# A change to a kernel

A Trainium2 kernel in Tile for eight cores. Each change is traced through the code before it is run; then its result is given, and at the end why.

## The inputs

From the reference program:

~~~python
kernel_name = 'mk_flamingo_gated_d1_seqx_r4_d23034'
~~~

The reference program's inputs, by name, type and shape, before any split over the cores:

~~~text
x: bfloat16 [32, 128, 256]
ctx_1024: bfloat16 [32, 128, 256]
g_xattn: bfloat16 [1]
g_ffn: bfloat16 [1]
L0_xattn_Wi: bfloat16 [256, 256]
L0_xattn_bi: bfloat16 [256]
L0_xattn_Wg: bfloat16 [256, 256]
L0_xattn_bg: bfloat16 [256]
L0_xattn_A: bfloat16 [256, 256]
L0_xattn_Bm: bfloat16 [256, 256]
L0_xattn_Wo: bfloat16 [256, 256]
L0_xattn_bo: bfloat16 [256]
L0_xattn_decay: bfloat16 [1, 16, 1]
L0_ffn_w_shared_in: bfloat16 [256, 512]
L0_ffn_w_shared_out: bfloat16 [256, 256]
L0_ffn_w1_shared: bfloat16 [256, 512]
L0_ffn_w2: bfloat16 [8, 256, 256]
L0_ffn_w_gate: bfloat16 [256, 8]
L0_ffn_gate_bias: bfloat16 [8]
~~~

## The kernel

This version passes the check below.

~~~python
import contextlib
from concourse import mybir
import concourse.bass as bass
dt = mybir.dt
ACT = mybir.ActivationFunctionType
OP = mybir.AluOpType
BF, F32, F16 = dt.bfloat16, dt.float32, dt.float16
NR = 4
TW = 32
SWEEPS = [22, 12, 8, 7]
def input_shard_spec():
    b8 = (("core_a", "core_b", "hbm"), None, None)
    return {"x": b8, "ctx_1024": b8}
def kernel(tc, ins, outs):
    nc = tc.nc
    out = outs[0]
    with contextlib.ExitStack() as es:
        cp = es.enter_context(tc.tile_pool(name="cp", bufs=1))
        wp = es.enter_context(tc.tile_pool(name="wp", bufs=2))
        psz = es.enter_context(tc.tile_pool(name="psz", bufs=3, space=bass.MemoryType.PSUM))
        psm = es.enter_context(tc.tile_pool(name="psm", bufs=3, space=bass.MemoryType.PSUM))
        psa = es.enter_context(tc.tile_pool(name="psa", bufs=2, space=bass.MemoryType.PSUM))
        def psum(shape, dtype=F32, pool=psm, tag="mm"):
            return pool.tile(shape, dtype, tag=tag, name=tag)
        x_d, c_d = ins["x"], ins["ctx_1024"]
        xt, ct = [], []
        for c in range(NR):
            xt.append(cp.tile([128, 256], BF, name=f"xt{c}"))
            ct.append(cp.tile([128, 256], BF, name=f"ct{c}"))
        def load_tok(eng, dst, src, c):
            eng.dma_start(out=dst[:], in_=src[:, TW * c:TW * (c + 1), :].rearrange("b t d -> t b d"))
        def load_w(eng, name, dst, key, n):
            eng.dma_start(out=dst[:], in_=ins[key][:, :].rearrange("(k p) n -> p k n", p=128))
        wn = {}
        for key in ("Wi", "Wg", "A", "Bm", "Wo"):
            wn[key] = cp.tile([128, 2, 256], BF, name="n" + key)
        wsi = cp.tile([128, 2, 512], BF, name="wsi")
        w1 = cp.tile([128, 2, 512], BF, name="w1")
        wso = cp.tile([128, 2, 256], BF, name="wso")
        w2 = cp.tile([128, 2, 8, 256], BF, name="w2")
        wgt = cp.tile([128, 2, 8], BF, name="wgt")
        bias = cp.tile([128, 3, 256], BF, name="bias")
        gbias = cp.tile([128, 8], BF, name="gbias")
        dec = cp.tile([128, 2], BF, name="dec")
        g2 = cp.tile([128, 2], BF, name="g2")
        nc.gpsimd.memset(bias[:], 0.0)
        nc.gpsimd.memset(gbias[:], 0.0)
        load_tok(nc.sync, ct[0], c_d, 0)
        load_tok(nc.scalar, xt[0], x_d, 0)
        load_w(nc.gpsimd, "Wi", wn["Wi"], "L0_xattn_Wi", 256)
        dsrc = ins["L0_xattn_decay"]
        for k in range(2):
            nc.sync.dma_start(
                out=dec[:, k:k + 1],
                in_=dsrc[0, 8 * k:8 * k + 8, 0:1].unsqueeze(1).broadcast_to([8, 16, 1]))
        load_w(nc.gpsimd, "Wg", wn["Wg"], "L0_xattn_Wg", 256)
        for i, key in enumerate(("L0_xattn_bi", "L0_xattn_bg", "L0_xattn_bo")):
            nc.sync.dma_start(out=bias[0:1, i, :], in_=ins[key][:].unsqueeze(0))
        load_w(nc.scalar, "A", wn["A"], "L0_xattn_A", 256)
        load_w(nc.gpsimd, "Bm", wn["Bm"], "L0_xattn_Bm", 256)
        for c in range(1, NR):
            load_tok(nc.sync, ct[c], c_d, c)
            load_tok(nc.gpsimd, xt[c], x_d, c)
        load_w(nc.sync, "Wo", wn["Wo"], "L0_xattn_Wo", 256)
        nc.sync.dma_start(out=gbias[0:1, :], in_=ins["L0_ffn_gate_bias"][:].unsqueeze(0))
        nc.sync.dma_start(out=g2[:, 0:1], in_=ins["g_xattn"][:].unsqueeze(0).broadcast_to([128, 1]))
        nc.sync.dma_start(out=g2[:, 1:2], in_=ins["g_ffn"][:].unsqueeze(0).broadcast_to([128, 1]))
        load_w(nc.sync, "wsi", wsi, "L0_ffn_w_shared_in", 512)
        load_w(nc.sync, "w1", w1, "L0_ffn_w1_shared", 512)
        load_w(nc.sync, "wgt", wgt, "L0_ffn_w_gate", 8)
        load_w(nc.sync, "wso", wso, "L0_ffn_w_shared_out", 256)
        for k in range(2):
            nc.sync.dma_start(
                out=w2[:, k, :, :],
                in_=ins["L0_ffn_w2"][:, 128 * k:128 * k + 128, :].rearrange("e p c -> p e c"))
        idf = cp.tile([128, 128], F32, name="idf")
        idb = cp.tile([128, 128], BF, name="idb")
        idh = cp.tile([128, 128], F16, name="idh")
        nc.gpsimd.memset(idf[:], 0.0)
        nc.gpsimd.affine_select(out=idf[:], in_=idf[:], compare_op=OP.not_equal, fill=1.0, base=0,
                                pattern=[[-1, 128]], channel_multiplier=1)
        nc.vector.tensor_copy(idb[:], idf[:])
        nc.vector.tensor_copy(idh[:], idf[:])
        onesr = cp.tile([128, 128], BF, name="onesr")
        nc.vector.memset(onesr[:], 0.0)
        nc.vector.memset(onesr[0:1, :], 1.0)
        mhalf = cp.tile([128, 1], F32, name="mhalf")
        nc.vector.memset(mhalf[:], -0.5)
        iot = cp.tile([128, 8], F32, name="iot")
        nc.gpsimd.iota(iot[:], pattern=[[1, 8]], base=0, channel_multiplier=0,
                       allow_small_or_imprecise_dtypes=True)
        sel = cp.tile([128, 8, 128], BF, name="sel")
        nc.vector.tensor_copy(sel[:], idf[:, 0:8].unsqueeze(2).broadcast_to([128, 8, 128]))
        wpad = [cp.tile([128, 128], BF, name=f"wpad{i}") for i in range(2)]
        for w in wpad:
            nc.gpsimd.memset(w[:], 0.0)
        decf = cp.tile([128, 2], F32, name="decf")
        nc.vector.tensor_copy(decf[:], dec[:])
        D0 = cp.tile([128, 2, 4, TW], F32, name="D0")
        for k in range(2):
            nc.vector.tensor_copy(D0[:, k, :, :].rearrange("p b t -> p (b t)"),
                                  decf[:, k:k + 1].broadcast_to([128, 4 * TW]))
        nc.vector.memset(D0[:, :, :, 0:1], 0.0)
        tg = cp.tile([128, 2], F32, name="tg")
        nc.scalar.activation(tg[:], g2[:], ACT.Tanh)
        WT = {}
        def make_wt(key, scale, eng):
            p = psum([128, 2, 256], BF)
            for ec in range(2):
                for dc in range(2):
                    nc.tensor.transpose(p[:, dc, 128 * ec:128 * ec + 128],
                                        wn[key][:, ec, 128 * dc:128 * dc + 128], idb[:])
            t = cp.tile([128, 2, 256], BF, name="T" + key)
            if eng is nc.scalar:
                nc.scalar.activation(t[:], p[:], ACT.Copy, scale=scale)
            elif scale == 1.0:
                nc.vector.tensor_copy(t[:], p[:])
            else:
                nc.vector.tensor_scalar(t[:], p[:], scale, None, OP.mult)
            WT[key] = t
        rprev = [None]
        G = cp.tile([128, 2, 512], F16, name="G")
        Phi = cp.tile([128, 2, 512], BF, name="Phi")
        Plo = cp.tile([128, 2, 512], BF, name="Plo")
        u = cp.tile([128, 2, 516], BF, name="u")
        nc.vector.memset(u[:, :, 0:4], 0.0)
        def layernorm_stats(src, nm):
            st = wp.tile([128, 6], F32, name="bst")
            nc.vector.bn_stats(st[:], src)
            mv = wp.tile([128, 2], F32, name="bmv")
            nc.vector.bn_aggr(mv[:], st[:])
            rs = wp.tile([128, 1], F32, name="brs")
            nc.gpsimd.tensor_scalar(rs[:], mv[:, 1:2], 1e-5, None, OP.add)
            nc.gpsimd.tensor_tensor(rs[:], rs[:], mhalf[:], OP.pow)
            return mv, rs
        def head(c):
            pc = psum([128, 2, 128], BF)
            for k in range(2):
                nc.tensor.transpose(pc[:, k, :], ct[c][:, 128 * k:128 * k + 128], idb[:])
            kv = wp.tile([128, 2, 4, TW], F32, name="kv")
            for k in range(2):
                nc.scalar.activation(kv[:, k, :, :].rearrange("p b t -> p t b"),
                                     pc[:, k, :].rearrange("p (t b) -> p t b", b=4), ACT.Square)
            if c > 0:
                for k in range(2):
                    nc.vector.scalar_tensor_tensor(
                        kv[:, k, :, 0:1], rprev[0][:, k, :, TW - 1:TW], decf[:, k:k + 1],
                        kv[:, k, :, 0:1], OP.mult, OP.add)
            r = wp.tile([128, 2, 4, TW], F32, name="r")
            nc.vector.tensor_tensor_scan(r[:].rearrange("p k b t -> p (k b t)"),
                                         D0[:].rearrange("p k b t -> p (k b t)"),
                                         kv[:].rearrange("p k b t -> p (k b t)"), 0.0, OP.mult, OP.add)
            rprev[0] = r
            mv, rs = layernorm_stats(xt[c][:], "q")
            q = wp.tile([128, 256], F32, name="q")
            nc.vector.tensor_scalar(q[:], xt[c][:], mv[:, 0:1], rs[:], OP.subtract, OP.mult)
            pq = psum([128, 2, 128])
            for k in range(2):
                nc.tensor.transpose(pq[:, k, :], q[:, 128 * k:128 * k + 128], idf[:])
            ret = wp.tile([128, 2, 128], F32, name="ret")
            for k in range(2):
                nc.vector.tensor_tensor(ret[:, k, :].rearrange("p (t b) -> p t b", b=4),
                                        pq[:, k, :].rearrange("p (t b) -> p t b", b=4),
                                        r[:, k, :, :].rearrange("p b t -> p t b"), OP.mult)
            rh = wp.tile([128, 2, 128], BF, name="rh")
            rl = wp.tile([128, 2, 128], BF, name="rl")
            nc.scalar.copy(rh[:], ret[:])
            nc.vector.tensor_tensor(rl[:], ret[:], rh[:], OP.subtract)
            def mmul(p, terms, b=None):
                for m in range(2):
                    seq = [(W[:, k, 128 * m:128 * m + 128], X[:, k, :]) for X, W in terms for k in range(2)]
                    if b is not None:
                        seq = [(bias[:, b, 128 * m:128 * m + 128], onesr[:])] + seq
                    for i, (l, rr) in enumerate(seq):
                        nc.tensor.matmul(p[:, m, :], l, rr, start=(i == 0), stop=(i == len(seq) - 1))
            pin = psum([128, 2, 128])
            mmul(pin, [(rh, WT["Wi"]), (rl, WT["Wi"])], 0)
            ih = wp.tile([128, 2, 128], BF, name="ih")
            il = wp.tile([128, 2, 128], BF, name="il")
            nc.scalar.copy(ih[:], pin[:])
            nc.vector.tensor_tensor(il[:], pin[:], ih[:], OP.subtract)
            pg = psum([128, 2, 128])
            mmul(pg, [(ih, WT["Wg"]), (il, WT["Wg"])], 1)
            th = wp.tile([128, 2, 128], F32, name="th")
            nc.scalar.activation(th[:], pg[:], ACT.Tanh, scale=0.5)
            cc = wp.tile([128, 2, 128], F32, name="cc")
            nc.vector.scalar_tensor_tensor(cc[:], th[:], 1.0, pin[:], OP.subtract, OP.mult, reverse0=True)
            nc.vector.tensor_scalar(G[:, :, 128 * c:128 * c + 128], th[:], 1.0, None, OP.add)
            ch = wp.tile([128, 2, 128], BF, name="ch")
            cl = wp.tile([128, 2, 128], BF, name="cl")
            nc.scalar.copy(ch[:], cc[:])
            nc.vector.tensor_tensor(cl[:], cc[:], ch[:], OP.subtract)
            pp = psum([128, 2, 128])
            mmul(pp, [(ih, WT["Bm"]), (il, WT["Bm"]), (ch, WT["A"]), (cl, WT["A"])])
            w = slice(128 * c, 128 * c + 128)
            nc.scalar.copy(Phi[:, :, w], pp[:])
            nc.vector.tensor_tensor(Plo[:, :, w], pp[:], Phi[:, :, w], OP.subtract)
            s = wp.tile([128, 2, 128], F16, name="s0")
            nc.scalar.activation(s[:], pp[:], ACT.Tanh)
            return s
        def emit_u(c, s, a, dst=None):
            lo, hi = 128 * c + 4 * a + 4, 128 * c + 128 + 4
            last = c == NR - 1
            if last:
                hi -= 4
            n = hi - lo
            for m in range(2):
                nc.vector.tensor_tensor(u[:, m, lo:hi], G_sh(m, lo, hi), s[:, m, 4 * a:4 * a + n], OP.mult)
        def G_sh(m, lo, hi):
            return G[:, m, lo:hi]
        def sweep(c, i, final):
            a = 0
            lo = 128 * c + 4 * a
            n = 128 - 4 * a
            z = psz.tile([128, 2, 128], F32, tag="z", name="z")
            nc.tensor.matmul(z[:, :, :], idb[:], Phi[:, :, lo:lo + n], start=True, stop=False, skip_group_check=True)
            nc.tensor.matmul(z[:, :, :], idb[:], Plo[:, :, lo:lo + n], start=False, stop=False, skip_group_check=True)
            if final:
                s = cp.tile([128, 2, 128], F16, name=f"sf{c}")
            else:
                s = wp.tile([128, 2, 128], F16, name=f"s{min(c,1)}")
            for m in range(2):
                for k in range(2):
                    nc.tensor.matmul(z[:, m, :], WT["A"][:, k, 128 * m:128 * m + 128], u[:, k, lo:lo + n],
                                     start=False, stop=True, skip_group_check=True)
                nc.scalar.activation(s[:, m, :], z[:, m, :], ACT.Tanh)
            return s, a
        fin = [None] * NR
        def tail(c, s):
            po = psum([128, 256], F32, psa, "acc")
            nc.tensor.matmul(po[:], onesr[:], bias[:, 2, :], start=True, stop=False)
            for k in range(2):
                nc.tensor.matmul(po[:], s[:, k, :], WT["Wo"][:, k, :], start=False, stop=(k == 1))
            y = wp.tile([128, 256], F32, name="y")
            nc.vector.scalar_tensor_tensor(y[:], po[:], tg[:, 0:1], xt[c][:], OP.mult, OP.add)
            mv, rs = layernorm_stats(y[:], "h")
            h = wp.tile([128, 256], F16, name="h")
            nc.vector.tensor_scalar(h[:], y[:], mv[:, 0:1], rs[:], OP.subtract, OP.mult)
            ph = psum([128, 2, 128], F16)
            for k in range(2):
                nc.tensor.transpose(ph[:, k, :], h[:, 128 * k:128 * k + 128], idh[:])
            hT = wp.tile([128, 2, 128], F16, name="hT")
            nc.scalar.copy(hT[:], ph[:])
            pl = psum([128, 8], F32, psa, "acc")
            nc.tensor.matmul(pl[:], onesr[:], gbias[:], start=True, stop=False)
            for k in range(2):
                nc.tensor.matmul(pl[:], hT[:, k, :], wgt[:, k, :], start=False, stop=(k == 1))
            lg = wp.tile([128, 8], F32, name="lg")
            nc.vector.tensor_copy(lg[:], pl[:])
            top = wp.tile([128, 8], F32, name="top")
            nc.vector.max(top[:], lg[:])
            idx = wp.tile([128, 8], dt.uint32, name="idx")
            nc.vector.max_index(idx[:], top[:], lg[:])
            idxf = wp.tile([128, 2], F32, name="idxf")
            nc.vector.tensor_copy(idxf[:], idx[:, 0:2])
            nm = wp.tile([128, 1], F32, name="nm")
            nc.vector.tensor_scalar(nm[:], top[:, 0:1], -1.0, None, OP.mult)
            ex = wp.tile([128, 8], F32, name="ex")
            sm = wp.tile([128, 1], F32, name="sm")
            nc.scalar.activation(ex[:], lg[:], ACT.Exp, bias=nm[:], accum_out=sm[:])
            rsm = wp.tile([128, 1], F32, name="rsm")
            nc.vector.reciprocal(rsm[:], sm[:])
            mk = wp.tile([128, 8], F32, name="mk")
            nc.vector.tensor_scalar(mk[:], iot[:], idxf[:, 0:1], 0.5, OP.is_equal, OP.mult)
            mk2 = wp.tile([128, 8], F32, name="mk2")
            nc.vector.tensor_scalar(mk2[:], iot[:], idxf[:, 1:2], 0.5, OP.is_equal, OP.mult)
            nc.vector.tensor_tensor(mk[:], mk[:], mk2[:], OP.add)
            wpd = wpad[c % 2]
            nc.vector.scalar_tensor_tensor(wpd[:, 0:8], ex[:], rsm[:], mk[:], OP.mult, OP.mult)
            pw = psum([128, 128], BF)
            nc.tensor.transpose(pw[:], wpd[:], idb[:])
            wT = wp.tile([128, 128], BF, name="wT")
            nc.scalar.copy(wT[:], pw[:])
            wb = wp.tile([128, 8, 128], BF, name="wb")
            for hf in range(2):
                pb = psum([128, 4, 128])
                for e in range(4):
                    nc.tensor.matmul(pb[:, e, :], sel[:, 4 * hf + e, :], wT[:], start=True, stop=True)
                nc.scalar.copy(wb[:, 4 * hf:4 * hf + 4, :], pb[:])
            hid = []
            for j, W in enumerate((wsi, w1)):
                pj = psum([128, 4, 128])
                for f in range(4):
                    for k in range(2):
                        nc.tensor.matmul(pj[:, f, :], W[:, k, 128 * f:128 * f + 128], hT[:, k, :],
                                         start=(k == 0), stop=(k == 1))
                t = wp.tile([128, 2, 128], F32, name=f"t{j}")
                nc.scalar.activation(t[:], pj[:, 0:2, :], ACT.Tanh, scale=0.5)
                t1 = wp.tile([128, 2, 128], F32, name=f"ta{j}")
                nc.vector.scalar_tensor_tensor(t1[:], t[:], 1.0, pj[:, 0:2, :], OP.add, OP.mult)
                hd = wp.tile([128, 2, 128], BF, name=f"hd{j}")
                nc.vector.scalar_tensor_tensor(hd[:], t1[:], 0.5 if j == 0 else 1.0, pj[:, 2:4, :],
                                               OP.mult, OP.mult)
                hid.append(hd)
            hw = wp.tile([128, 2, 8, 128], BF, name="hw")
            for k in range(2):
                nc.vector.tensor_tensor(hw[:, k, :, :], wb[:],
                                        hid[1][:, k, :].unsqueeze(1).broadcast_to([128, 8, 128]), OP.mult)
            pf = psum([128, 256], F32, psa, "acc")
            for k in range(2):
                nc.tensor.matmul(pf[:], hid[0][:, k, :], wso[:, k, :], start=(k == 0), stop=False)
            for e in range(8):
                for k in range(2):
                    nc.tensor.matmul(pf[:], hw[:, k, e, :], w2[:, k, e, :], start=False,
                                     stop=(e == 7 and k == 1))
            o = cp.tile([128, 256], BF, name=f"o{c}")
            nc.vector.scalar_tensor_tensor(o[:], pf[:], tg[:, 1:2], y[:], OP.mult, OP.add)
            every = cp.tile([128, 8, 256], BF, name=f"ev{c}")
            with tc.collective(replica_groups=[list(range(8))], shared_outs=[every[:]], sems=1) as cc:
                cc.remote_dma_broadcast_einops(every[:], o[:], remote_sem=cc.sems[0], repeat="R p f -> S p R f")
                cc.wait_inc(cc.sems[0], 16, acquire=[every[:]])
            for q in range(8):
                eng = nc.sync if q % 2 else nc.scalar
                eng.dma_start(
                    out=out[4 * q:4 * q + 4, TW * c:TW * c + TW, :].rearrange("b t d -> t b d"),
                    in_=every[:, q, :])
        make_wt("Wi", 1.0, nc.scalar)
        make_wt("Wg", 1.0, nc.vector)
        make_wt("A", 0.5, nc.scalar)
        make_wt("Bm", 1.0, nc.vector)
        svals = []
        for c in range(NR):
            svals.append(head(c))
        make_wt("Wo", 1.0, nc.scalar)
        for c in range(NR):
            emit_u(c, svals[c], 0)
        sfin = [None] * NR
        for i in range(max(SWEEPS)):
            for c in range(NR):
                if i < SWEEPS[c]:
                    final = i == SWEEPS[c] - 1
                    s, a = sweep(c, i, final)
                    if final:
                        sfin[c] = s
                    emit_u(c, s, a)
        for c in reversed(range(NR)):
            tail(c, sfin[c])
~~~

## The check

Each version is built for the chip and then run in the instruction-level simulator with its race detector on. The run must end, and the outputs must be finite and agree with the reference within bounds. A version can fail by a data race, a semaphore race, a deadlock, NaN or inf, wrong values, a read of memory that it has not written, or a refusal by the build. The simulator fills memory that was never written with NaN and refuses most reads of bytes that still belong to an earlier tile. Tile gives a tile its slot at its first write; tiles of one tag take their slots in the order in which the code first writes them, while other ready work may be reordered; a deadlock over slots is found when the kernel is built.

## Change 1, to the kernel above

~~~diff
--- before.py
+++ after.py
@@ -4,10 +4,11 @@
 dt = mybir.dt
 ACT = mybir.ActivationFunctionType
 OP = mybir.AluOpType
+AX = mybir.AxisListType
 BF, F32, F16 = dt.bfloat16, dt.float32, dt.float16
 NR = 4
 TW = 32
-SWEEPS = [22, 12, 8, 7]
+SWEEPS = [8, 5, 4, 3]
 def input_shard_spec():
     b8 = (("core_a", "core_b", "hbm"), None, None)
     return {"x": b8, "ctx_1024": b8}
@@ -17,83 +18,81 @@
     with contextlib.ExitStack() as es:
         cp = es.enter_context(tc.tile_pool(name="cp", bufs=1))
         wp = es.enter_context(tc.tile_pool(name="wp", bufs=2))
-        psz = es.enter_context(tc.tile_pool(name="psz", bufs=3, space=bass.MemoryType.PSUM))
+        psz = es.enter_context(tc.tile_pool(name="psz", bufs=1, space=bass.MemoryType.PSUM))
         psm = es.enter_context(tc.tile_pool(name="psm", bufs=3, space=bass.MemoryType.PSUM))
         psa = es.enter_context(tc.tile_pool(name="psa", bufs=2, space=bass.MemoryType.PSUM))
         def psum(shape, dtype=F32, pool=psm, tag="mm"):
             return pool.tile(shape, dtype, tag=tag, name=tag)
         x_d, c_d = ins["x"], ins["ctx_1024"]
-        xt, ct = [], []
-        for c in range(NR):
-            xt.append(cp.tile([128, 256], BF, name=f"xt{c}"))
-            ct.append(cp.tile([128, 256], BF, name=f"ct{c}"))
-        def load_tok(eng, dst, src, c):
-            eng.dma_start(out=dst[:], in_=src[:, TW * c:TW * (c + 1), :].rearrange("b t d -> t b d"))
-        def load_w(eng, name, dst, key, n):
-            eng.dma_start(out=dst[:], in_=ins[key][:, :].rearrange("(k p) n -> p k n", p=128))
-        wn = {}
-        for key in ("Wi", "Wg", "A", "Bm", "Wo"):
-            wn[key] = cp.tile([128, 2, 256], BF, name="n" + key)
+        xt = [cp.tile([128, 256], BF, name=f"xt{c}") for c in range(NR)]
+        ct = [cp.tile([128, 256], BF, name=f"ct{c}") for c in range(NR)]
+        wn = {k: cp.tile([128, 2, 256], BF, name="n" + k) for k in ("Wi", "Wg", "A", "Bm", "Wo")}
         wsi = cp.tile([128, 2, 512], BF, name="wsi")
         w1 = cp.tile([128, 2, 512], BF, name="w1")
         wso = cp.tile([128, 2, 256], BF, name="wso")
         w2 = cp.tile([128, 2, 8, 256], BF, name="w2")
         wgt = cp.tile([128, 2, 8], BF, name="wgt")
-        bias = cp.tile([128, 3, 256], BF, name="bias")
-        gbias = cp.tile([128, 8], BF, name="gbias")
+        wgh = cp.tile([128, 2, 8], BF, name="wgh")
+        bias = cp.tile([1, 3, 256], BF, name="bias")
+        bos = cp.tile([1, 256], F16, name="bos")
+        gbias = cp.tile([1, 8], BF, name="gbias")
+        gbh = cp.tile([1, 8], BF, name="gbh")
         dec = cp.tile([128, 2], BF, name="dec")
         g2 = cp.tile([128, 2], BF, name="g2")
-        nc.gpsimd.memset(bias[:], 0.0)
-        nc.gpsimd.memset(gbias[:], 0.0)
+        idf = cp.tile([128, 128], F32, name="idf")
+        idb = cp.tile([128, 128], BF, name="idb")
+        idh = cp.tile([128, 128], F16, name="idh")
+        zw = cp.tile([128, 512], BF, name="zw")
+        onesr = cp.tile([1, 128], BF, name="onesr")
+        onesh = cp.tile([1, 128], F16, name="onesh")
+        iot = cp.tile([128, 2, 8], dt.uint32, name="iot")
+        act0 = cp.tile([128, 1], F32, name="act0")
+        mhalf = cp.tile([128, 1], F32, name="mhalf")
+        nc.vector.memset(act0[:], 0.0)
+        nc.vector.memset(zw[:], 0.0)
+        nc.gpsimd.memset(idf[:], 0.0)
+        nc.gpsimd.affine_select(out=idf[:], in_=idf[:], compare_op=OP.not_equal, fill=1.0, base=0,
+                                pattern=[[-1, 128]], channel_multiplier=1)
+        nc.vector.tensor_copy(idb[:], idf[:])
+        nc.vector.tensor_copy(idh[:], idf[:])
+        nc.vector.memset(onesr[:], 1.0)
+        nc.vector.memset(onesh[:], 1.0)
+        nc.vector.memset(mhalf[:], -0.5)
+        junk = cp.tile([128, 1], F32, name="junk")
+        nc.scalar.activation(junk[:], act0[:], ACT.Silu)
+        def load_tok(eng, dst, src, c):
+            eng.dma_start(out=dst[:], in_=src[:, TW * c:TW * (c + 1), :].rearrange("b t d -> t b d"))
+        def load_w(eng, dst, key, n):
+            eng.dma_start(out=dst[:], in_=ins[key][:, :].rearrange("(k p) n -> p k n", p=128))
         load_tok(nc.sync, ct[0], c_d, 0)
         load_tok(nc.scalar, xt[0], x_d, 0)
-        load_w(nc.gpsimd, "Wi", wn["Wi"], "L0_xattn_Wi", 256)
         dsrc = ins["L0_xattn_decay"]
         for k in range(2):
             nc.sync.dma_start(
                 out=dec[:, k:k + 1],
                 in_=dsrc[0, 8 * k:8 * k + 8, 0:1].unsqueeze(1).broadcast_to([8, 16, 1]))
-        load_w(nc.gpsimd, "Wg", wn["Wg"], "L0_xattn_Wg", 256)
-        for i, key in enumerate(("L0_xattn_bi", "L0_xattn_bg", "L0_xattn_bo")):
-            nc.sync.dma_start(out=bias[0:1, i, :], in_=ins[key][:].unsqueeze(0))
-        load_w(nc.scalar, "A", wn["A"], "L0_xattn_A", 256)
-        load_w(nc.gpsimd, "Bm", wn["Bm"], "L0_xattn_Bm", 256)
+        load_w(nc.scalar, wn["Wi"], "L0_xattn_Wi", 256)
+        load_w(nc.scalar, wn["Wg"], "L0_xattn_Wg", 256)
+        nc.sync.dma_start(out=bias[0:1, 0, :], in_=ins["L0_xattn_bi"][:].unsqueeze(0))
+        nc.sync.dma_start(out=bias[0:1, 1, :], in_=ins["L0_xattn_bg"][:].unsqueeze(0))
+        load_w(nc.sync, wn["A"], "L0_xattn_A", 256)
+        load_w(nc.sync, wn["Bm"], "L0_xattn_Bm", 256)
         for c in range(1, NR):
-            load_tok(nc.sync, ct[c], c_d, c)
+            load_tok(nc.gpsimd, ct[c], c_d, c)
             load_tok(nc.gpsimd, xt[c], x_d, c)
-        load_w(nc.sync, "Wo", wn["Wo"], "L0_xattn_Wo", 256)
+        load_w(nc.sync, wn["Wo"], "L0_xattn_Wo", 256)
+        nc.sync.dma_start(out=bias[0:1, 2, :], in_=ins["L0_xattn_bo"][:].unsqueeze(0))
         nc.sync.dma_start(out=gbias[0:1, :], in_=ins["L0_ffn_gate_bias"][:].unsqueeze(0))
         nc.sync.dma_start(out=g2[:, 0:1], in_=ins["g_xattn"][:].unsqueeze(0).broadcast_to([128, 1]))
         nc.sync.dma_start(out=g2[:, 1:2], in_=ins["g_ffn"][:].unsqueeze(0).broadcast_to([128, 1]))
-        load_w(nc.sync, "wsi", wsi, "L0_ffn_w_shared_in", 512)
-        load_w(nc.sync, "w1", w1, "L0_ffn_w1_shared", 512)
-        load_w(nc.sync, "wgt", wgt, "L0_ffn_w_gate", 8)
-        load_w(nc.sync, "wso", wso, "L0_ffn_w_shared_out", 256)
+        load_w(nc.sync, wgt, "L0_ffn_w_gate", 8)
+        load_w(nc.sync, wsi, "L0_ffn_w_shared_in", 512)
+        load_w(nc.sync, w1, "L0_ffn_w1_shared", 512)
+        load_w(nc.sync, wso, "L0_ffn_w_shared_out", 256)
         for k in range(2):
             nc.sync.dma_start(
                 out=w2[:, k, :, :],
                 in_=ins["L0_ffn_w2"][:, 128 * k:128 * k + 128, :].rearrange("e p c -> p e c"))
-        idf = cp.tile([128, 128], F32, name="idf")
-        idb = cp.tile([128, 128], BF, name="idb")
-        idh = cp.tile([128, 128], F16, name="idh")
-        nc.gpsimd.memset(idf[:], 0.0)
-        nc.gpsimd.affine_select(out=idf[:], in_=idf[:], compare_op=OP.not_equal, fill=1.0, base=0,
-                                pattern=[[-1, 128]], channel_multiplier=1)
-        nc.vector.tensor_copy(idb[:], idf[:])
-        nc.vector.tensor_copy(idh[:], idf[:])
-        onesr = cp.tile([128, 128], BF, name="onesr")
-        nc.vector.memset(onesr[:], 0.0)
-        nc.vector.memset(onesr[0:1, :], 1.0)
-        mhalf = cp.tile([128, 1], F32, name="mhalf")
-        nc.vector.memset(mhalf[:], -0.5)
-        iot = cp.tile([128, 8], F32, name="iot")
-        nc.gpsimd.iota(iot[:], pattern=[[1, 8]], base=0, channel_multiplier=0,
-                       allow_small_or_imprecise_dtypes=True)
-        sel = cp.tile([128, 8, 128], BF, name="sel")
-        nc.vector.tensor_copy(sel[:], idf[:, 0:8].unsqueeze(2).broadcast_to([128, 8, 128]))
-        wpad = [cp.tile([128, 128], BF, name=f"wpad{i}") for i in range(2)]
-        for w in wpad:
-            nc.gpsimd.memset(w[:], 0.0)
         decf = cp.tile([128, 2], F32, name="decf")
         nc.vector.tensor_copy(decf[:], dec[:])
         D0 = cp.tile([128, 2, 4, TW], F32, name="D0")
@@ -101,29 +100,28 @@
             nc.vector.tensor_copy(D0[:, k, :, :].rearrange("p b t -> p (b t)"),
                                   decf[:, k:k + 1].broadcast_to([128, 4 * TW]))
         nc.vector.memset(D0[:, :, :, 0:1], 0.0)
-        tg = cp.tile([128, 2], F32, name="tg")
-        nc.scalar.activation(tg[:], g2[:], ACT.Tanh)
-        WT = {}
-        def make_wt(key, scale, eng):
+        TT = {}
+        def make_wt(key, outs_):
             p = psum([128, 2, 256], BF)
             for ec in range(2):
                 for dc in range(2):
                     nc.tensor.transpose(p[:, dc, 128 * ec:128 * ec + 128],
                                         wn[key][:, ec, 128 * dc:128 * dc + 128], idb[:])
-            t = cp.tile([128, 2, 256], BF, name="T" + key)
-            if eng is nc.scalar:
-                nc.scalar.activation(t[:], p[:], ACT.Copy, scale=scale)
-            elif scale == 1.0:
-                nc.vector.tensor_copy(t[:], p[:])
-            else:
-                nc.vector.tensor_scalar(t[:], p[:], scale, None, OP.mult)
-            WT[key] = t
-        rprev = [None]
+            for name, dty, scale, eng in outs_:
+                t = cp.tile([128, 2, 256], dty, name="T" + name)
+                if eng is nc.scalar:
+                    nc.scalar.activation(t[:], p[:], ACT.Copy, scale=scale)
+                else:
+                    nc.vector.tensor_scalar(t[:], p[:], scale, None, OP.mult)
+                TT[name] = t
         G = cp.tile([128, 2, 512], F16, name="G")
         Phi = cp.tile([128, 2, 512], BF, name="Phi")
         Plo = cp.tile([128, 2, 512], BF, name="Plo")
-        u = cp.tile([128, 2, 516], BF, name="u")
+        u = cp.tile([128, 2, 512], F16, name="u")
         nc.vector.memset(u[:, :, 0:4], 0.0)
+        sw = cp.tile([128, 2, 512], F16, name="sw")
+        sf = cp.tile([128, 2, 512], F16, name="sf")
+        rprev = [None]
         def layernorm_stats(src, nm):
             st = wp.tile([128, 6], F32, name="bst")
             nc.vector.bn_stats(st[:], src)
@@ -134,13 +132,13 @@
             nc.gpsimd.tensor_tensor(rs[:], rs[:], mhalf[:], OP.pow)
             return mv, rs
         def head(c):
+            w = slice(128 * c, 128 * c + 128)
             pc = psum([128, 2, 128], BF)
             for k in range(2):
                 nc.tensor.transpose(pc[:, k, :], ct[c][:, 128 * k:128 * k + 128], idb[:])
             kv = wp.tile([128, 2, 4, TW], F32, name="kv")
-            for k in range(2):
-                nc.scalar.activation(kv[:, k, :, :].rearrange("p b t -> p t b"),
-                                     pc[:, k, :].rearrange("p (t b) -> p t b", b=4), ACT.Square)
+            nc.scalar.activation(kv[:].rearrange("p k b t -> p k t b"),
+                                 pc[:].rearrange("p k (t b) -> p k t b", b=4), ACT.Square)
             if c > 0:
                 for k in range(2):
                     nc.vector.scalar_tensor_tensor(
@@ -153,185 +151,190 @@
             rprev[0] = r
             mv, rs = layernorm_stats(xt[c][:], "q")
             q = wp.tile([128, 256], F32, name="q")
-            nc.vector.tensor_scalar(q[:], xt[c][:], mv[:, 0:1], rs[:], OP.subtract, OP.mult)
+            qe = nc.vector if c == 0 else nc.gpsimd
+            qe.tensor_scalar(q[:], xt[c][:], mv[:, 0:1], rs[:], OP.subtract, OP.mult)
             pq = psum([128, 2, 128])
             for k in range(2):
                 nc.tensor.transpose(pq[:, k, :], q[:, 128 * k:128 * k + 128], idf[:])
             ret = wp.tile([128, 2, 128], F32, name="ret")
-            for k in range(2):
-                nc.vector.tensor_tensor(ret[:, k, :].rearrange("p (t b) -> p t b", b=4),
-                                        pq[:, k, :].rearrange("p (t b) -> p t b", b=4),
-                                        r[:, k, :, :].rearrange("p b t -> p t b"), OP.mult)
-            rh = wp.tile([128, 2, 128], BF, name="rh")
-            rl = wp.tile([128, 2, 128], BF, name="rl")
-            nc.scalar.copy(rh[:], ret[:])
-            nc.vector.tensor_tensor(rl[:], ret[:], rh[:], OP.subtract)
+            nc.vector.tensor_tensor(ret[:].rearrange("p k (t b) -> p k t b", b=4),
+                                    pq[:].rearrange("p k (t b) -> p k t b", b=4),
+                                    r[:].rearrange("p k b t -> p k t b"), OP.mult)
             def mmul(p, terms, b=None):
                 for m in range(2):
-                    seq = [(W[:, k, 128 * m:128 * m + 128], X[:, k, :]) for X, W in terms for k in range(2)]
+                    ms = slice(128 * m, 128 * m + 128)
+                    seq = [(TT[W][:, k, ms], X[:, k, :]) for X, W in terms for k in range(2)]
                     if b is not None:
-                        seq = [(bias[:, b, 128 * m:128 * m + 128], onesr[:])] + seq
+                        seq = [(bias[0:1, b, ms], onesr[0:1, :])] + seq
                     for i, (l, rr) in enumerate(seq):
                         nc.tensor.matmul(p[:, m, :], l, rr, start=(i == 0), stop=(i == len(seq) - 1))
             pin = psum([128, 2, 128])
-            mmul(pin, [(rh, WT["Wi"]), (rl, WT["Wi"])], 0)
+            mmul(pin, [(ret, "Wi32")], 0)
             ih = wp.tile([128, 2, 128], BF, name="ih")
             il = wp.tile([128, 2, 128], BF, name="il")
             nc.scalar.copy(ih[:], pin[:])
             nc.vector.tensor_tensor(il[:], pin[:], ih[:], OP.subtract)
             pg = psum([128, 2, 128])
-            mmul(pg, [(ih, WT["Wg"]), (il, WT["Wg"])], 1)
+            mmul(pg, [(ih, "Wg"), (il, "Wg")], 1)
             th = wp.tile([128, 2, 128], F32, name="th")
             nc.scalar.activation(th[:], pg[:], ACT.Tanh, scale=0.5)
             cc = wp.tile([128, 2, 128], F32, name="cc")
             nc.vector.scalar_tensor_tensor(cc[:], th[:], 1.0, pin[:], OP.subtract, OP.mult, reverse0=True)
-            nc.vector.tensor_scalar(G[:, :, 128 * c:128 * c + 128], th[:], 1.0, None, OP.add)
-            ch = wp.tile([128, 2, 128], BF, name="ch")
-            cl = wp.tile([128, 2, 128], BF, name="cl")
-            nc.scalar.copy(ch[:], cc[:])
-            nc.vector.tensor_tensor(cl[:], cc[:], ch[:], OP.subtract)
+            nc.gpsimd.tensor_scalar(G[:, :, w], th[:], 1.0, None, OP.add)
             pp = psum([128, 2, 128])
-            mmul(pp, [(ih, WT["Bm"]), (il, WT["Bm"]), (ch, WT["A"]), (cl, WT["A"])])
-            w = slice(128 * c, 128 * c + 128)
+            mmul(pp, [(ih, "Bm"), (il, "Bm"), (cc, "A32")])
+            nc.scalar.activation(sw[:, :, w], pp[:], ACT.Tanh)
             nc.scalar.copy(Phi[:, :, w], pp[:])
             nc.vector.tensor_tensor(Plo[:, :, w], pp[:], Phi[:, :, w], OP.subtract)
-            s = wp.tile([128, 2, 128], F16, name="s0")
-            nc.scalar.activation(s[:], pp[:], ACT.Tanh)
-            return s
-        def emit_u(c, s, a, dst=None):
-            lo, hi = 128 * c + 4 * a + 4, 128 * c + 128 + 4
-            last = c == NR - 1
-            if last:
-                hi -= 4
-            n = hi - lo
-            for m in range(2):
-                nc.vector.tensor_tensor(u[:, m, lo:hi], G_sh(m, lo, hi), s[:, m, 4 * a:4 * a + n], OP.mult)
-        def G_sh(m, lo, hi):
-            return G[:, m, lo:hi]
-        def sweep(c, i, final):
-            a = 0
-            lo = 128 * c + 4 * a
-            n = 128 - 4 * a
-            z = psz.tile([128, 2, 128], F32, tag="z", name="z")
-            nc.tensor.matmul(z[:, :, :], idb[:], Phi[:, :, lo:lo + n], start=True, stop=False, skip_group_check=True)
-            nc.tensor.matmul(z[:, :, :], idb[:], Plo[:, :, lo:lo + n], start=False, stop=False, skip_group_check=True)
-            if final:
-                s = cp.tile([128, 2, 128], F16, name=f"sf{c}")
-            else:
-                s = wp.tile([128, 2, 128], F16, name=f"s{min(c,1)}")
-            for m in range(2):
-                for k in range(2):
-                    nc.tensor.matmul(z[:, m, :], WT["A"][:, k, 128 * m:128 * m + 128], u[:, k, lo:lo + n],
-                                     start=False, stop=True, skip_group_check=True)
-                nc.scalar.activation(s[:, m, :], z[:, m, :], ACT.Tanh)
-            return s, a
-        fin = [None] * NR
-        def tail(c, s):
-            po = psum([128, 256], F32, psa, "acc")
-            nc.tensor.matmul(po[:], onesr[:], bias[:, 2, :], start=True, stop=False)
-            for k in range(2):
-                nc.tensor.matmul(po[:], s[:, k, :], WT["Wo"][:, k, :], start=False, stop=(k == 1))
-            y = wp.tile([128, 256], F32, name="y")
-            nc.vector.scalar_tensor_tensor(y[:], po[:], tg[:, 0:1], xt[c][:], OP.mult, OP.add)
-            mv, rs = layernorm_stats(y[:], "h")
+        def emit_u(c, lo, m=None):
+            ms = slice(0, 2) if m is None else slice(m, m + 1)
+            hi = 128 * c + 128
+            nc.vector.tensor_tensor(u[:, ms, lo + 4:hi], G[:, ms, lo + 4:hi], sw[:, ms, lo:hi - 4], OP.mult)
+        badm = cp.tile([128, NR], F32, name="badm")
+        def solve(c):
+            w = slice(128 * c, 128 * c + 128)
+            emit_u(c, 128 * c)
+            for i in range(1, SWEEPS[c] + 1):
+                final = i == SWEEPS[c]
+                a = 0 if final else (i if c == 0 else i - 1)
+                lo, hi = 128 * c + 4 * a, 128 * c + 128
+                n = hi - lo
+                dst = sf if final else sw
+                if c == 0:
+                    z = [psum([128, 128], F32, psz, f"z{m}") for m in range(2)]
+                    for m in range(2):
+                        nc.tensor.matmul(z[m][:, 0:n], idb[:], Phi[:, m, lo:hi], start=True, stop=False)
+                        nc.tensor.matmul(z[m][:, 0:n], idb[:], Plo[:, m, lo:hi], start=False, stop=False)
+                    for k in range(2):
+                        for m in range(2):
+                            nc.tensor.matmul(z[m][:, 0:n], TT["A"][:, k, 128 * m:128 * m + 128], u[:, k, lo:hi],
+                                             start=False, stop=(k == 1))
+                    for m in range(2):
+                        nc.scalar.activation(dst[:, m, lo:hi], z[m][:, 0:n], ACT.Tanh)
+                        if not final:
+                            emit_u(c, lo, m)
+                else:
+                    z = psum([128, 2, 128], F32, psz, "zz")
+                    nc.tensor.matmul(z[:, :, 0:n], idb[:], Phi[:, :, lo:hi], start=True, stop=False,
+                                     skip_group_check=True)
+                    nc.tensor.matmul(z[:, :, 0:n], idb[:], Plo[:, :, lo:hi], start=False, stop=False,
+                                     skip_group_check=True)
+                    for k in range(2):
+                        for m in range(2):
+                            nc.tensor.matmul(z[:, m, 0:n], TT["A"][:, k, 128 * m:128 * m + 128], u[:, k, lo:hi],
+                                             start=False, stop=(k == 1), skip_group_check=True)
+                    nc.scalar.activation(dst[:, :, lo:hi], z[:, :, 0:n], ACT.Tanh)
+                    if not final:
+                        emit_u(c, lo)
+            if c + 1 < NR:
+                nc.vector.tensor_tensor(u[:, :, hi:hi + 4], G[:, :, hi:hi + 4], sf[:, :, hi - 4:hi], OP.mult)
+            d = wp.tile([128, 2, 128], F16, name="d")
+            nc.gpsimd.tensor_tensor(d[:], sf[:, :, w], sw[:, :, w], OP.subtract)
+            nc.vector.tensor_reduce(badm[:, c:c + 1], d[:], AX.XY, OP.max, apply_absolute_value=True)
+        def tail(c):
+            w = slice(128 * c, 128 * c + 128)
+            py = psum([128, 256], F32, psa, "acc")
+            nc.tensor.matmul(py[:], idb[:], xt[c][:], start=True, stop=False, skip_group_check=True)
+            nc.tensor.matmul(py[:], onesh[0:1, :], bos[0:1, :], start=False, stop=False, skip_group_check=True)
+            for k in range(2):
+                nc.tensor.matmul(py[:], sf[:, k, w], TT["Wo"][:, k, :], start=False, stop=(k == 1),
+                                 skip_group_check=True)
+            mv, rs = layernorm_stats(py[:], "h")
             h = wp.tile([128, 256], F16, name="h")
-            nc.vector.tensor_scalar(h[:], y[:], mv[:, 0:1], rs[:], OP.subtract, OP.mult)
+            nc.vector.tensor_scalar(h[:], py[:], mv[:, 0:1], rs[:], OP.subtract, OP.mult)
             ph = psum([128, 2, 128], F16)
             for k in range(2):
                 nc.tensor.transpose(ph[:, k, :], h[:, 128 * k:128 * k + 128], idh[:])
             hT = wp.tile([128, 2, 128], F16, name="hT")
             nc.scalar.copy(hT[:], ph[:])
-            pl = psum([128, 8], F32, psa, "acc")
-            nc.tensor.matmul(pl[:], onesr[:], gbias[:], start=True, stop=False)
-            for k in range(2):
-                nc.tensor.matmul(pl[:], hT[:, k, :], wgt[:, k, :], start=False, stop=(k == 1))
-            lg = wp.tile([128, 8], F32, name="lg")
-            nc.vector.tensor_copy(lg[:], pl[:])
+            pl = psum([128, 8], F32)
+            nc.tensor.matmul(pl[:], onesr[0:1, :], gbh[0:1, :], start=True, stop=False)
+            for k in range(2):
+                nc.tensor.matmul(pl[:], hT[:, k, :], wgh[:, k, :], start=False, stop=(k == 1))
             top = wp.tile([128, 8], F32, name="top")
-            nc.vector.max(top[:], lg[:])
+            nc.vector.max(top[:], pl[:])
+            tt = wp.tile([128, 8], F32, name="tt")
+            nc.scalar.activation(tt[:], pl[:], ACT.Tanh, bias=top[:, 0:1], scale=-1.0)
             idx = wp.tile([128, 8], dt.uint32, name="idx")
-            nc.vector.max_index(idx[:], top[:], lg[:])
-            idxf = wp.tile([128, 2], F32, name="idxf")
-            nc.vector.tensor_copy(idxf[:], idx[:, 0:2])
-            nm = wp.tile([128, 1], F32, name="nm")
-            nc.vector.tensor_scalar(nm[:], top[:, 0:1], -1.0, None, OP.mult)
+            nc.vector.max_index(idx[:], top[:], pl[:])
+            eq = wp.tile([128, 2, 8], F32, name="eq")
+            nc.vector.tensor_tensor(eq[:], iot[:], idx[:, 0:2].unsqueeze(2).broadcast_to([128, 2, 8]), OP.is_equal)
+            mk = wp.tile([128, 8], F32, name="mk")
+            nc.vector.tensor_tensor(mk[:], eq[:, 0, :], eq[:, 1, :], OP.add)
+            t1 = wp.tile([128, 8], F32, name="t1")
+            nc.vector.tensor_scalar(t1[:], tt[:], 1.0, None, OP.add)
             ex = wp.tile([128, 8], F32, name="ex")
             sm = wp.tile([128, 1], F32, name="sm")
-            nc.scalar.activation(ex[:], lg[:], ACT.Exp, bias=nm[:], accum_out=sm[:])
+            nc.vector.scalar_tensor_tensor(ex[:], tt[:], 1.0, t1[:], OP.subtract, OP.divide,
+                                           accum_out=sm[:])
             rsm = wp.tile([128, 1], F32, name="rsm")
             nc.vector.reciprocal(rsm[:], sm[:])
-            mk = wp.tile([128, 8], F32, name="mk")
-            nc.vector.tensor_scalar(mk[:], iot[:], idxf[:, 0:1], 0.5, OP.is_equal, OP.mult)
-            mk2 = wp.tile([128, 8], F32, name="mk2")
-            nc.vector.tensor_scalar(mk2[:], iot[:], idxf[:, 1:2], 0.5, OP.is_equal, OP.mult)
-            nc.vector.tensor_tensor(mk[:], mk[:], mk2[:], OP.add)
-            wpd = wpad[c % 2]
-            nc.vector.scalar_tensor_tensor(wpd[:, 0:8], ex[:], rsm[:], mk[:], OP.mult, OP.mult)
-            pw = psum([128, 128], BF)
-            nc.tensor.transpose(pw[:], wpd[:], idb[:])
-            wT = wp.tile([128, 128], BF, name="wT")
-            nc.scalar.copy(wT[:], pw[:])
+            we = wp.tile([128, 8], BF, name="we")
+            nc.vector.scalar_tensor_tensor(we[:], ex[:], rsm[:], mk[:], OP.mult, OP.mult)
             wb = wp.tile([128, 8, 128], BF, name="wb")
             for hf in range(2):
                 pb = psum([128, 4, 128])
                 for e in range(4):
-                    nc.tensor.matmul(pb[:, e, :], sel[:, 4 * hf + e, :], wT[:], start=True, stop=True)
+                    nc.tensor.matmul(pb[:, e, :], we[:, 4 * hf + e:4 * hf + e + 1].broadcast_to([128, 128]),
+                                     idb[:], start=True, stop=True)
                 nc.scalar.copy(wb[:, 4 * hf:4 * hf + 4, :], pb[:])
             hid = []
-            for j, W in enumerate((wsi, w1)):
+            for j, W in ((1, w1), (0, wsi)):
                 pj = psum([128, 4, 128])
                 for f in range(4):
                     for k in range(2):
                         nc.tensor.matmul(pj[:, f, :], W[:, k, 128 * f:128 * f + 128], hT[:, k, :],
                                          start=(k == 0), stop=(k == 1))
-                t = wp.tile([128, 2, 128], F32, name=f"t{j}")
-                nc.scalar.activation(t[:], pj[:, 0:2, :], ACT.Tanh, scale=0.5)
-                t1 = wp.tile([128, 2, 128], F32, name=f"ta{j}")
-                nc.vector.scalar_tensor_tensor(t1[:], t[:], 1.0, pj[:, 0:2, :], OP.add, OP.mult)
+                sa = wp.tile([128, 2, 128], F32, name=f"sa{j}")
+                nc.scalar.activation(sa[:], pj[:, 0:2, :], ACT.Silu)
                 hd = wp.tile([128, 2, 128], BF, name=f"hd{j}")
-                nc.vector.scalar_tensor_tensor(hd[:], t1[:], 0.5 if j == 0 else 1.0, pj[:, 2:4, :],
-                                               OP.mult, OP.mult)
+                nc.vector.scalar_tensor_tensor(hd[:], sa[:], tg[:, 1:2], pj[:, 2:4, :], OP.mult, OP.mult)
                 hid.append(hd)
             hw = wp.tile([128, 2, 8, 128], BF, name="hw")
             for k in range(2):
                 nc.vector.tensor_tensor(hw[:, k, :, :], wb[:],
-                                        hid[1][:, k, :].unsqueeze(1).broadcast_to([128, 8, 128]), OP.mult)
-            pf = psum([128, 256], F32, psa, "acc")
-            for k in range(2):
-                nc.tensor.matmul(pf[:], hid[0][:, k, :], wso[:, k, :], start=(k == 0), stop=False)
-            for e in range(8):
-                for k in range(2):
-                    nc.tensor.matmul(pf[:], hw[:, k, e, :], w2[:, k, e, :], start=False,
-                                     stop=(e == 7 and k == 1))
+                                        hid[0][:, k, :].unsqueeze(1).broadcast_to([128, 8, 128]), OP.mult)
+            for k in range(2):
+                nc.tensor.matmul(py[:], hid[1][:, k, :], wso[:, k, :], start=False, stop=False,
+                                 skip_group_check=True)
+            for k in range(2):
+                for e in range(8):
+                    nc.tensor.matmul(py[:], hw[:, k, e, :], w2[:, k, e, :], start=False,
+                                     stop=(e == 7 and k == 1), skip_group_check=True)
             o = cp.tile([128, 256], BF, name=f"o{c}")
-            nc.vector.scalar_tensor_tensor(o[:], pf[:], tg[:, 1:2], y[:], OP.mult, OP.add)
+            nc.scalar.copy(o[:], py[:])
             every = cp.tile([128, 8, 256], BF, name=f"ev{c}")
             with tc.collective(replica_groups=[list(range(8))], shared_outs=[every[:]], sems=1) as cc:
                 cc.remote_dma_broadcast_einops(every[:], o[:], remote_sem=cc.sems[0], repeat="R p f -> S p R f")
                 cc.wait_inc(cc.sems[0], 16, acquire=[every[:]])
-            for q in range(8):
-                eng = nc.sync if q % 2 else nc.scalar
+            for b in range(4):
+                eng = nc.scalar if (c == NR - 1 and b % 2) else nc.sync
                 eng.dma_start(
-                    out=out[4 * q:4 * q + 4, TW * c:TW * c + TW, :].rearrange("b t d -> t b d"),
-                    in_=every[:, q, :])
-        make_wt("Wi", 1.0, nc.scalar)
-        make_wt("Wg", 1.0, nc.vector)
-        make_wt("A", 0.5, nc.scalar)
-        make_wt("Bm", 1.0, nc.vector)
-        svals = []
-        for c in range(NR):
-            svals.append(head(c))
-        make_wt("Wo", 1.0, nc.scalar)
-        for c in range(NR):
-            emit_u(c, svals[c], 0)
-        sfin = [None] * NR
-        for i in range(max(SWEEPS)):
-            for c in range(NR):
-                if i < SWEEPS[c]:
-                    final = i == SWEEPS[c] - 1
-                    s, a = sweep(c, i, final)
-                    if final:
-                        sfin[c] = s
-                    emit_u(c, s, a)
-        for c in reversed(range(NR)):
-            tail(c, sfin[c])
+                    out=out[:, TW * c:TW * c + TW, :].rearrange("(r b) t d -> b t r d", b=4)[b],
+                    in_=every[:].rearrange("(t b) r d -> b t r d", b=4)[b])
+        for i in range(10):
+            pwm = psum([128, 512], F32, psz, "zz")
+            nc.tensor.matmul(pwm[:], zw[:, 0:128], zw[:], start=True, stop=True)
+        make_wt("Wi", [("Wi32", F32, 1.0, nc.scalar)])
+        make_wt("Wg", [("Wg", BF, 1.0, nc.vector)])
+        make_wt("A", [("A32", F32, 0.5, nc.scalar), ("A", BF, 0.5, nc.vector)])
+        make_wt("Bm", [("Bm", BF, 1.0, nc.scalar)])
+        head(0)
+        solve(0)
+        head(1)
+        tg = cp.tile([128, 2], F32, name="tg")
+        nc.scalar.activation(tg[:], g2[:], ACT.Tanh)
+        make_wt("Wo", [("Wo", F16, tg[:, 0:1], nc.vector)])
+        nc.gpsimd.iota(iot[:], pattern=[[0, 2], [1, 8]], base=0, channel_multiplier=0)
+        nc.gpsimd.tensor_scalar(bos[:], bias[0:1, 2, :], tg[0:1, 0:1], None, OP.mult)
+        nc.gpsimd.tensor_scalar(wgh[:], wgt[:], 0.5, None, OP.mult)
+        nc.gpsimd.tensor_scalar(gbh[:], gbias[:], 0.5, None, OP.mult)
+        solve(1)
+        tail(0)
+        head(2)
+        solve(2)
+        tail(1)
+        head(3)
+        solve(3)
+        tail(2)
+        tail(3)
~~~

### Trace

1. Hunks in order.
 - Header: `AX` is added; `SWEEPS` becomes [8, 5, 4, 3].
 - Pools: `psz` goes from 3 to 1 buffer.
 - Constants: `bias`, `gbias`, `onesr` shrink to one partition; new `wgh`, `bos`, `gbh`, `zw`, `onesh`, `act0`, `junk`; `iot` becomes uint32 [128, 2, 8]; `sel` and `wpad` go.
 - Loads: queues are reassigned.
 - `make_wt`: several outputs per transpose, held in `TT`.
 - State: `u` becomes F16 with 512 columns; `sw` and `sf` are new, 512 columns each.
 - `head`: float32 matmuls for `ret` and `cc`; `G` is written by gpsimd; tanh goes into `sw`.
 - `emit_u`/`sweep` become `emit_u`/`solve`, with PSUM tags `z0`, `z1`, `zz`; `badm` and `d` are new.
 - `tail`: one accumulator `py`, tanh-based softmax, Silu, broadcast stationary operand, four output DMAs of stride-4 partitions.
 - Driver: heads and solves now interleave.

2. PSUM space. `psz` has tags `z0`, `z1`, `zz` at one buffer each: 3 banks. `psm` has tag `mm` at 3 buffers: 3 banks. `psa` has tag `acc` at 2: 2 banks. The sum is 8 of 8 banks. The largest tiles, `pwm` [128, 512] F32 and `pb` and `pj` [128, 4, 128] F32, are 2048 bytes, one bank each, so it fits exactly.

3. One-partition operands. `bias[0:1, b, ms]` and `onesr[0:1, :]` have one contraction row, fully written by DMA and by `nc.vector.memset(onesr[:], 1.0)`. The sum is what the zero-padded 128-row form gave. `bos`, `wgh`, `gbh` are written by gpsimd before `tail(0)` in the code. `tg` is created before `make_wt("Wo", ...)` and before `bos`, and the closure `tail` looks it up only when called. All names are defined in time.

4. Accumulation in `solve(c)` for c > 0. Phi's matmul with `start=True` covers `z[:, :, 0:n]`, both halves in one bank; everything later uses `start=False`. The Trainium skill's PSUM page says the first such matmul clears the bits of the whole bank, and no second start occurs here. For c = 0 the halves are in separate banks. Both forms add correctly.

5. Softmax. `wgh` and `gbh` are halved, so `pl` is half the logits and `tt` = tanh((max − l)/2). (tt − 1)/(tt + 1) = −exp(l − max). `sm` is the negative sum, and `ex` times its reciprocal is positive. The old 0.5 in `mk` paired with an unhalved x(1 + tanh(x/2)) = 2·silu(x); `ACT.Silu` removes both. The gate `tg[:, 1:2]` moves into `hd`, and the gate `tg[:, 0:1]` into Wo and `bos`. The algebra matches.

6. Expert broadcast. `we[:, e:e+1].broadcast_to([128, 128])` as stationary gives out[m, n] = Σ_p we[p]·idb[p, n] = we[n], the former `sel` product. Nothing is lost by dropping `wpad`.

7. Output DMA. `every` has partition 4t + b. `"(t b) r d -> b t r d"` at b picks partitions b, b + 4, ..., 32 of them, against `out` batch 4r + b. Before, batch 4q + b came from partition 4t + b, slot q. The mapping is the same.

8. `solve(0)`, first trips. `emit_u(0, 0)` writes `u[:, :, 4:128]` from `G[:, :, 4:128]` and `sw[:, :, 0:124]`, all written by `head(0)`; columns 0..3 are the memset zero. i = 1: a = 1, lo = 4, n = 124, reads `u[..., 4:128]`; `sw[..., 4:128]` is rewritten and `emit_u(0, 4, m)` refreshes `u[8:128]`. i = 4: lo = 16, n = 112. i = 8: final, a = 0, lo = 0, n = 128, and all of `sf[..., 0:128]` is written. Reads inside the chunk are covered.

9. The hand-over to the next chunk. Since c + 1 = 1 < 4, `solve(0)` runs `nc.vector.tensor_tensor(u[:, :, hi:hi + 4], G[:, :, hi:hi + 4], sf[:, :, hi - 4:hi], OP.mult)` with hi = 128. It reads `sf[..., 124:128]`, written in the final trip, and `G[:, :, 128:132]`. Who has written those G columns?

10. The only writer of `G` is `nc.gpsimd.tensor_scalar(G[:, :, w], ...)` in `head(c)`, with w = 128c to 128c + 128. `head(0)` writes columns 0..127. Columns 128..255 come from `head(1)`. The driver reads `head(0)`, `solve(0)`, `head(1)`, so the multiply precedes that writer in program order. No memset covers `G`.

11. Could scheduling rescue it? Tile records accesses as they are traced, so `head(1)`'s write to `G[:, :, 128:256]` follows an earlier read of the same columns: a write-after-read dependency that keeps the read first. `G` is in `cp`, with one buffer and its own name, so no earlier tile held valid G values there. The read takes fill bytes on every schedule.

12. Is the result used? `u[..., 128:132]` is not rewritten: `emit_u(1, 128)` starts at column 132, later ones no lower. In `solve(1)`, i = 1: a = 0, lo = 128, so `u[:, k, 128:256]` feeds the matmul. The same pattern recurs: `solve(1)` reads `G[256:260]` before `head(2)`, and `solve(2)` reads `G[384:388]` before `head(3)`. `solve(3)` skips the line. In the passing code all `emit_u` calls came after all four heads, which is the ordering removed here.

13. Remaining places, briefly. `d` reads `sw` and `sf` over the whole chunk, both written; `badm` has no consumer. `py` holds a partial sum when `bn_stats` reads it; the PSUM page says the hardware allows a synchronised read of a partial sum, all the matmuls into `py` use `skip_group_check=True`, and the later ones still use `start=False`. Two `acc` buffers serve one `py` per tail. The gpsimd additions read SBUF only, in keeping with its lack of a PSUM port.

14. Weighing. Space, operand placement and algebra show no earlier refusal in the printed lines. The certain fault is the read of `G[:, :, 128:132]` at the end of `solve(0)`, before `head(1)` has written it, on every schedule. So the forecast is a read of never-written memory, with NaN as the nearest other label.

Verdict before the run: it reads memory that it has not written, or goes out of bounds (chance of passing: 4 in 100).

### Result

The version read memory that it had not written, or went out of bounds.

~~~text
concourse.bass_interp.WorkerFailure: Worker process crashed during simulation: 1 (exit code 1), 2 (exit code 1), 3 (exit code 1), 4 (exit code 1), 5 (exit code 1), 6 (exit code 1), 7 (exit code 1), 8 (exit code 1)
Worker 1 raised RuntimeError: Attempt to read data for sbuf tensor G_189 (id: 43) accessed memory that's uninitialized
(The other workers' errors are in this exception's `raised`, and on stderr.)
~~~

## Why change 1 failed

Another version passed the same check. Against the failing version:

~~~diff
--- before.py
+++ after.py
@@ -194,6 +194,9 @@
         def solve(c):
             w = slice(128 * c, 128 * c + 128)
             emit_u(c, 128 * c)
+            if c > 0:
+                b0 = 128 * c
+                nc.vector.tensor_tensor(u[:, :, b0:b0 + 4], G[:, :, b0:b0 + 4], sf[:, :, b0 - 4:b0], OP.mult)
             for i in range(1, SWEEPS[c] + 1):
                 final = i == SWEEPS[c]
                 a = 0 if final else (i if c == 0 else i - 1)
@@ -226,8 +229,6 @@
                     nc.scalar.activation(dst[:, :, lo:hi], z[:, :, 0:n], ACT.Tanh)
                     if not final:
                         emit_u(c, lo)
-            if c + 1 < NR:
-                nc.vector.tensor_tensor(u[:, :, hi:hi + 4], G[:, :, hi:hi + 4], sf[:, :, hi - 4:hi], OP.mult)
             d = wp.tile([128, 2, 128], F16, name="d")
             nc.gpsimd.tensor_tensor(d[:], sf[:, :, w], sw[:, :, w], OP.subtract)
             nc.vector.tensor_reduce(badm[:, c:c + 1], d[:], AX.XY, OP.max, apply_absolute_value=True)
@@ -265,7 +266,8 @@
             nc.vector.tensor_scalar(t1[:], tt[:], 1.0, None, OP.add)
             ex = wp.tile([128, 8], F32, name="ex")
             sm = wp.tile([128, 1], F32, name="sm")
-            nc.vector.scalar_tensor_tensor(ex[:], tt[:], 1.0, t1[:], OP.subtract, OP.divide,
+            nc.vector.reciprocal(t1[:], t1[:])
+            nc.vector.scalar_tensor_tensor(ex[:], tt[:], 1.0, t1[:], OP.subtract, OP.mult,
                                            accum_out=sm[:])
             rsm = wp.tile([128, 1], F32, name="rsm")
             nc.vector.reciprocal(rsm[:], sm[:])
~~~

A block near the end of `solve(c)`, just before `d` is made, causes it: `if c + 1 < NR:` followed by `nc.vector.tensor_tensor(u[:, :, hi:hi + 4], G[:, :, hi:hi + 4], sf[:, :, hi - 4:hi], OP.mult)`. For c = 0, hi is 128, so columns 128 to 131 of `G` are read. The only writer of `G` is `nc.gpsimd.tensor_scalar(G[:, :, w], ...)` in `head(c)`. `head(0)` fills columns 0 to 127, and columns 128 to 255 wait for `head(1)`, which the driver calls after `solve(0)`. The message names `G_189` as uninitialized. It gives no columns, but this is the first read in the code that nothing precedes with a write.

The deciding rule comes from the code, with the message: a write that follows a read in the program cannot supply it. In the first kernel all four `head` calls preceded every `emit_u`, which protected the same boundary columns.

The repair deletes that block and puts the product at the start of `solve(c)` for c > 0, with b0 = 128c. There `head(c)` has written `G` and `solve(c - 1)` has written `sf`. This is a cure. The diff's other hunk, in `tail`, replaces `OP.divide` by a reciprocal and `OP.mult`; it does not touch `G`, so it has no part in this message, and whether it was needed is not shown. A chip would multiply whatever SBUF held into `u[:, :, 128:132]`, which feeds `solve(1)` and is not rewritten, so the code settles that its values would be unfounded (not run).

The trace in hindsight. The forecast was right. Steps 9 and 10 decided it, by asking who had written `G[:, :, 128:132]` when `solve(0)` ends. The numbers recount: hi = 128 for c = 0; i = 4 gives lo = 16 and n = 112; `emit_u(1, 128)` starts at column 132; PSUM takes 3 + 3 + 2 = 8 banks.

Step 12's recurrences, `G[256:260]` before `head(2)` and `G[384:388]` before `head(3)`, are true in the code but were not run, since the first read stopped the simulation; the passing version has neither. The result settles step 11's doubt: the scheduler did not place `head(1)`'s write before the read.

To carry over. When a loop of all heads followed by all solves is interleaved chunk by chunk, check each read that crosses a chunk boundary, here the next chunk's first four columns of `G`, for a writer earlier in the new call order.
